# A change to a kernel

A Trainium2 kernel in raw Bass for eight cores. Each change is traced through the code before it is run; then its result is given, and at the end why.

## The inputs

From the reference program:

~~~python
kernel_name = 'mk_seq_preln_d1_jaxref_1024_cc2df4'
def setup_inputs(seed: int = 0):
    np.random.seed(seed)
    _w = jnp.asarray
    def _L0_attn_setup():
        import jax, jax.numpy as jnp
        import numpy as np
        N_EMBD = 1024
        N_HEAD = 16
        HEAD_SIZE = 64
        LN_EPS = 0.001
        key = jax.random.key(seed)
        ks = jax.random.split(key, 7)
        B, S, D, H, E = (4, 2048, N_EMBD, N_HEAD, HEAD_SIZE)
        x = jax.random.normal(ks[0], (B, S, D), dtype=jnp.float32)
        scale = 1.0 / np.sqrt(D)
        Wq = jax.random.normal(ks[1], (H, D, E), dtype=jnp.float32) * scale
        Wk = jax.random.normal(ks[2], (H, D, E), dtype=jnp.float32) * scale
        Wv = jax.random.normal(ks[3], (H, D, E), dtype=jnp.float32) * scale
        Wo = jax.random.normal(ks[4], (H * E, D), dtype=jnp.float32) * scale
        gamma = jnp.ones((D,), dtype=jnp.float32)
        beta = jnp.zeros((D,), dtype=jnp.float32)
        return {'x': x, 'Wq': Wq, 'Wk': Wk, 'Wv': Wv, 'Wo': Wo, 'gamma': gamma, 'beta': beta}
    _L0_attn_in = _L0_attn_setup()
    def _L0_ffn_setup():
        import jax, jax.numpy as jnp
        import numpy as np
        DIM = 1024
        HIDDEN = 3072
        SCALE = 1.0 / 127.0
        def _dequant(w_int, dtype):
            return w_int.astype(dtype) * jnp.asarray(SCALE, dtype)
        key = jax.random.key(seed)
        k_x, k_g, k_u, k_d = jax.random.split(key, 4)
        x = jax.random.normal(k_x, (4, 2048, DIM), dtype=jnp.float32)
        w_gate = jax.random.randint(k_g, (HIDDEN, DIM), -127, 128, dtype=jnp.int32)
        w_up = jax.random.randint(k_u, (HIDDEN, DIM), -127, 128, dtype=jnp.int32)
        w_down = jax.random.randint(k_d, (DIM, HIDDEN), -127, 128, dtype=jnp.int32)
        return {'x': x, 'w_gate': w_gate, 'w_up': w_up, 'w_down': w_down}
    _L0_ffn_in = _L0_ffn_setup()
    _d = {
        "L0_attn_x": _L0_attn_in["x"],
        "L0_attn_Wq": _L0_attn_in["Wq"],
        "L0_attn_Wk": _L0_attn_in["Wk"],
        "L0_attn_Wv": _L0_attn_in["Wv"],
        "L0_attn_Wo": _L0_attn_in["Wo"],
        "L0_attn_gamma": _L0_attn_in["gamma"],
        "L0_attn_beta": _L0_attn_in["beta"],
        "L0_ffn_w_gate": _L0_ffn_in["w_gate"],
        "L0_ffn_w_up": _L0_ffn_in["w_up"],
        "L0_ffn_w_down": _L0_ffn_in["w_down"],
    }
    _x0 = _d["L0_attn_x"]
    _d["L0_attn_x"] = jax.random.normal(jax.random.fold_in(jax.random.key(seed), 1), (16, 2048, 1024), dtype=_x0.dtype)
    del _x0
    return _d
~~~

## The kernel

This version passes the check below.

~~~python
import numpy as np
import concourse.bass as bass
import concourse.mybir as mybir
from concourse.alu_op_type import AluOpType
from concourse.bass_utils import run_bass_kernel_spmd
from collections import namedtuple
from contextlib import ExitStack
F32 = mybir.dt.float32
BF16 = mybir.dt.bfloat16
I32 = mybir.dt.int32
ACT = mybir.ActivationFunctionType
AX = mybir.AxisListType
ALU = AluOpType
NCORE = 8
B_TOT = 16
SEQ = 2048
D = 1024
NHC = 24
NCH = 8
LN_EPS_PRE = 1e-5
LN_EPS_3 = 1e-3
QRING = 8
ARING = 16
NPB = 4
FILL = [(x[:-1], int(x[-1])) for x in """q4 q5 q6 q7 k4 nq1 b0 b1 k5 b2 b3 k6 b4 b5 k7 b6 b7 v4 nk1 w0 w1
v5 v6 s1 v7 t0 t1 t2 t3 w2 w3 q0 q1 q2 q3 w4 w5 k0 nq0 k1 k2 k3 w6 w7 v0 nk0 v1 v2 s0 v3""".split()]
TICKS = {"q": 8, "k": 8, "v": 8, "w": 8, "b": 1, "nq": 1, "nk": 1, "t": 4, "s": 1}
LN1_STAT = {("w", 3): (2, 0), ("k", 1): (2, 1), ("q", 5): (1, 2), ("b", 7): (1, 3)}
LN1_R = {("q", 0): (2, 0), ("k", 2): (2, 1), ("q", 6): (1, 2), ("v", 4): (1, 3)}
LN1_Z = {("q", 1): (2, 0), ("k", 3): (2, 1), ("q", 7): (1, 2), ("nk", 1): (1, 3)}
LN3_A = {("v", 5): 0, ("q", 0): 1, ("k", 0): 2, ("w", 7): 3}
LN3_R = {("v", 5): 0, ("q", 1): 1, ("nq", 0): 2, ("w", 7): 3}
LN3_X = {("v", 7): 0, ("q", 2): 1, ("k", 1): 2, ("v", 0): 3}
LN2_S0 = {("t", 0): 0, ("q", 3): 1, ("k", 2): 2, ("v", 1): 3}
LN2_S1 = {("t", 1): 0, ("w", 4): 1, ("k", 3): 2, ("v", 2): 3}
LN2_R = {("t", 2): 0, ("w", 5): 1, ("w", 6): 2, ("s", 0): 3}
LN2_Z = {("t", 3): 0, ("k", 0): 1, ("w", 7): 2, ("v", 3): 3}
SEMS = """d_cf d_gb d_cb d_ce d_xin d_xr0 d_xr1 d_xr2 d_x1s0 d_x1s1 d_x1s2 d_z2s d_wo d_zi0 d_zi1
d_wd0 d_wd1 d_wd2 d_xf0 d_xf1 d_xf2 d_o0 d_o1 d_o2 ex sc av mk anc sln inv fmm fed fea sq bnd st1
rln r1 zd st3 r3 xb vs vx st2 r2 z2d tmm tev gmm umm silu hm dmm oadd""".split()
Sems = namedtuple("Sems", SEMS)
class Tally(dict):
    def __call__(self, name, k=1):
        self[name] = self.get(name, 0) + k
        return self[name]
    def now(self, name):
        return self.get(name, 0)
def ntiles(g):
    return 4 * (g % 4) + 4
def width(g, tau):
    j = tau - 4 * (g % 4)
    return (512, 0) if j <= 0 else (512 - 128 * j, 128 * j)
def first_step(g):
    return sum(8 * ntiles(c) for c in range(g))
NSTEP = first_step(NCH)
NDUO = NSTEP // 2
TILE_OF = [(g, pr, tau) for g in range(NCH) for pr in range(8) for tau in range(ntiles(g))]
def chunk_of(g, kind, i):
    if kind in ("b", "w"):
        return g - 1
    if kind == "t":
        return g + 1
    if kind in ("q", "k", "v"):
        return g if i >= 4 else g + 1
    return g if i == 1 else g + 1
def here(g, kind, i):
    return 0 <= chunk_of(g, kind, i) < NCH
def normed(g):
    return 1 <= g <= NCH
def portions(g):
    items = [(k, i, TICKS[k]) for k, i in FILL]
    if g < 0 or g >= NCH:
        return [[(k, i, 0, n) for k, i, n in items]]
    steps = [width(g, tau)[0] + 100 for _ in range(8) for tau in range(ntiles(g))]
    total, every = sum(n for _, _, n in items), sum(steps)
    out, done, at, pos, before = [], 0, 0, 0, 0
    for m in range(0, len(steps), 2):
        done += steps[m] + steps[m + 1]
        goal = -(-total * done // every)
        duo = []
        while at < len(items) and goal > before + pos:
            k, i, n = items[at]
            take = min(n - pos, goal - before - pos)
            duo.append((k, i, pos, pos + take))
            pos += take
            if pos == n:
                at, pos, before = at + 1, 0, before + n
        out.append(duo)
    return out
PORTIONS = {g: portions(g) for g in range(-1, NCH + 1)}
def ended(g, m):
    return [(kind, i) for kind, i, lo, hi in PORTIONS[g][m] if hi == TICKS[kind]]
def on_act(g, kind):
    return kind in ("q", "k", "v") and (g < 0 or g % 4 < 2 or (g % 4 == 2 and kind == "v"))
GROUPS = [(g, k, i) for g in range(-1, NCH + 1) for k, i in FILL if here(g, k, i)]
GROUP_NO = {key: f + 1 for f, key in enumerate(GROUPS)}
EMPTIED = [(0, 0)]
for _g, _k, _i in GROUPS:
    _d, _a = EMPTIED[-1]
    EMPTIED.append((_d, _a + 1) if on_act(_g, _k) else (_d + 1, _a))
def kent(seq, c, p):
    if seq == 0:
        return c * 8 + p
    return ((0, 1, 8, 9, 16, 17, 24, 25), (2, 3, 4, 5, 6, 7, 10, 11),
            (12, 13, 14, 15, 18, 19, 20, 21), (22, 23, 26, 27, 28, 29, 30, 31))[c][p]
def vent(seq, t, half):
    if seq == 0:
        return half * 16 + t
    if half == 0:
        return t if t < 4 else t + 4
    return 4 + t if t < 4 else 16 + t
def seq_of(c, kind, i):
    return 16 * c + 8 * (i // 4) + (4 if kind == "k" else 0) + i % 4
def norm_no(c, kind, i):
    return 4 * c + 2 * i + (1 if kind == "nk" else 0)
NORMS = sorted(((norm_no(chunk_of(g, k, i), k, i), (g, k, i)) for g, k, i in GROUPS if k in ("nq", "nk")))
def build_program():
    nc = bass.Bass("TRN2", target_bir_lowering=False, dynamic_dma_scratch_size=8192)
    dx = nc.dram_tensor("x", [2 * SEQ, D], F32, kind="ExternalInput")
    dwq = nc.dram_tensor("wq", [8, 128, D], F32, kind="ExternalInput")
    dwk = nc.dram_tensor("wk", [8, 128, D], F32, kind="ExternalInput")
    dwv = nc.dram_tensor("wv", [8, 128, D], F32, kind="ExternalInput")
    dwo = nc.dram_tensor("wo", [8, 128, D], F32, kind="ExternalInput")
    dwg = nc.dram_tensor("wg", [NHC, 128, D], I32, kind="ExternalInput")
    dwu = nc.dram_tensor("wu", [NHC, 128, D], I32, kind="ExternalInput")
    dwd = nc.dram_tensor("wd", [NHC, 128, D], I32, kind="ExternalInput")
    dgb = nc.dram_tensor("gb", [128, 2 * D], F32, kind="ExternalInput")
    dcb = nc.dram_tensor("cb", [128, 1384], F32, kind="ExternalInput")
    dcf = nc.dram_tensor("cf", [128, 138], F32, kind="ExternalInput")
    dx1 = nc.dram_tensor("x1", [2 * SEQ, D], F32, kind="Internal")
    dz2 = nc.dram_tensor("z2", [2 * SEQ, D], BF16, kind="Internal")
    dout = nc.dram_tensor("o", [2 * SEQ, D], F32, kind="ExternalOutput")
    base = 8320
    def at(name, shape, dtype, offset):
        return nc.alloc_sbuf_tensor_at(name, shape, dtype, offset=base + offset)
    wq = at("wq_s", [128, 8, 8, 128], BF16, 0)
    wk = at("wk_s", [128, 8, 8, 128], BF16, 16384)
    wv = at("wv_s", [128, 2, 8, 512], BF16, 32768)
    wo = at("wo_s", [128, 8, D], BF16, 49152)
    kb = at("kb", [128, 32, 512], BF16, 65536)
    vb = at("vb", [128, 32, 512], BF16, 98304)
    zt = at("zt", [128, 8, 512], BF16, 131072)
    qb = at("qb", [128, QRING, 512], BF16, 139264)
    an = at("an", [128, ARING, 512], BF16, 147456)
    gam = at("gam", [128, D], F32, 163840)
    bet = at("bet", [128, D], F32, 167936)
    xin = at("xin", [128, D], F32, 172032)
    zb = at("zb", [128, 4, D], BF16, 176128)
    xr = [at("xr%d" % i, [128, D], F32, 184320 + 4096 * i) for i in range(3)]
    yb = at("yb", [128, D], F32, 196608)
    z2b = at("z2b", [128, D], BF16, 200704)
    pb = [at("pb%d" % i, [128, 2, 512], BF16, 202752 + 2048 * i) for i in range(NPB)]
    inv = at("inv", [128, 512], BF16, 210944)
    sqb = at("sqb", [128, 4, 512], BF16, 211968)
    cb = at("cb_s", [128, 1384], BF16, 217088)
    cf = at("cf_s", [128, 138], F32, 219872)
    small = at("small", [128, 118], F32, 220448)
    spots = ([2048 * i for i in (0, 1, 2, 3, 8, 9, 10, 11, 16, 17, 18, 19)]
             + [2048 * i for i in (4, 5, 6, 7, 12, 13, 14, 15, 20, 21, 22, 23)] + [131072 + 2048 * i for i in range(4)]
             + [65536 + 1024 * e for e in (0, 8, 2, 4, 12, 14, 22, 26)]
             + [98304 + 1024 * e for e in (0, 2, 8, 10, 12, 14, 16, 18)]
             + [65536 + 1024 * e for e in (16, 24, 6, 10, 18, 20, 28, 30)]
             + [98304 + 1024 * e for e in (4, 6, 20, 22, 24, 26, 28, 30)]
             + [139264 + 2048 * i for i in range(4)] + [49152 + 2048 * i for i in range(8)])
    fw = [at("fw%d" % i, [128, D], BF16, spots[i]) for i in range(72)]
    wg, wu, wd = fw[0:48:2], fw[1:48:2], fw[48:72]
    hb = at("hb", [128, NHC, 512], BF16, 147456)
    z2t = [at("z2t%d" % i, [128, 8, 512], BF16, 172032 + 8192 * i) for i in range(2)]
    xf = [at("xf%d" % i, [128, D], F32, 188416 + 4096 * i) for i in range(3)]
    sg = [at("sg%d" % i, [128, 512], F32, 200704 + 2048 * i) for i in range(2)]
    zi = [at("zi%d" % i, [128, D], BF16, 204800 + 2048 * i) for i in range(2)]
    mask = cb[:, 0:128]
    ident = cb[:, 128:256]
    heads32 = cb[:, 256:288]
    head_a = cf[:, 134:138]
    head_b = cf[:, 0:4]
    neg16 = cf[:, 4:132]
    eps1 = cf[:, 132:133]
    eps3 = cf[:, 133:134]
    lnt = [[small[:, 2 * k + i:2 * k + i + 1] for i in range(2)] for k in range(3)]
    r3s = [small[:, 6 + i:7 + i] for i in range(2)]
    r2s = [small[:, 8 + i:9 + i] for i in range(2)]
    mv3 = [small[:, 10 + 2 * i:12 + 2 * i] for i in range(2)]
    mv2 = [small[:, 14 + 2 * i:16 + 2 * i] for i in range(2)]
    mv1 = [small[:, 18 + 2 * i:20 + 2 * i] for i in range(4)]
    qm = small[:, 26:28]
    km = small[:, 28:30]
    kn = small[:, 30:32]
    b2 = small[:, 32:34]
    bias = [small[:, 34 + 8 * i:42 + 8 * i] for i in range(2)]
    bexp = small[:, 50:66]
    r1s = [small[:, 66 + i:67 + i] for i in range(16)]
    bns = [small[:, 82 + 12 * k:94 + 12 * k] for k in range(3)]
    def onesw(pr):
        return cb[:, 295 - pr:359 - pr]
    def esel(pr):
        return cb[:, 360 + 128 * pr:488 + 128 * pr]
    def qent(g, p):
        return (8 * g + p) % QRING
    def aent(g, p):
        return (8 * g + p) % ARING
    def xbuf(c, i):
        return (xin, xr[0], xr[1], xr[2])[i] if c == 0 else xin
    def rows(dram, c, i):
        t = 4 * c + i
        return dram[128 * t:128 * t + 128, :]
    with ExitStack() as stack:
        ent = stack.enter_context
        s01 = ent(nc.psum_tensor("s01", [128, 2, 512], F32))
        s23 = ent(nc.psum_tensor("s23", [128, 2, 512], F32))
        p4 = ent(nc.psum_tensor("p4", [128, 512], F32))
        p5 = ent(nc.psum_tensor("p5", [128, 512], F32))
        p6 = ent(nc.psum_tensor("p6", [128, 512], F32))
        p7 = ent(nc.psum_tensor("p7", [128, 512], F32))
        spair = [s01, s23]
        fbank = [p6, p7]
        gbank = [s01[:, 0, :], s01[:, 1, :]]
        ubank = [s23[:, 0, :], s23[:, 1, :]]
        dbank = [p4, p5]
        S = Sems(*[ent(nc.semaphore(name)) for name in SEMS])
        d_w = [ent(nc.semaphore("d_w%d" % i)) for i in range(24)]
        d_x0 = [ent(nc.semaphore("d_x0_%d" % i)) for i in range(4)]
        d_xr = [S.d_xr0, S.d_xr1, S.d_xr2]
        d_x1s = [S.d_x1s0, S.d_x1s1, S.d_x1s2]
        d_zi = [S.d_zi0, S.d_zi1]
        d_wd = [S.d_wd0, S.d_wd1, S.d_wd2]
        d_xf = [S.d_xf0, S.d_xf1, S.d_xf2]
        d_o = [S.d_o0, S.d_o1, S.d_o2]
        with nc.Block() as blk0:
            every = list(S) + d_w + d_x0
            @blk0.vector
            def _(v0):
                for sem in every[0::4]:
                    v0.sem_clear(sem)
            @blk0.scalar
            def _(a0):
                for sem in every[1::4]:
                    a0.sem_clear(sem)
            @blk0.sync
            def _(y0):
                for sem in every[2::4]:
                    y0.sem_clear(sem)
            @blk0.gpsimd
            def _(g0):
                for sem in every[3::4]:
                    g0.sem_clear(sem)
        block = ent(nc.Block())
        @block.tensor
        def _(pe):
            n = Tally()
            pe.wait_ge(S.d_cf, 16)
            pe.wait_ge(S.d_cb, 16)
            def emptied(f):
                if on_act(*GROUPS[f - 1][:2]):
                    pe.wait_ge(S.fea, EMPTIED[f][1])
                else:
                    pe.wait_ge(S.fed, EMPTIED[f][0])
            def all_emptied(f):
                pe.wait_ge(S.fed, EMPTIED[f][0])
                if EMPTIED[f][1]:
                    pe.wait_ge(S.fea, EMPTIED[f][1])
            def project(w_of, rhs_of, lo, hi, bank):
                for dc in range(lo, hi):
                    for h in range(2):
                        r = slice(64 * h, 64 * h + 64)
                        last = pe.matmul(bank[r, :], w_of(dc)[:, r], rhs_of(dc), start=(dc == 0),
                                         stop=(dc == 7), tile_position=(0, 64 * h),
                                         skip_group_check=True)
                if hi == 8:
                    last.then_inc(S.fmm, 1)
            def fill(g, kind, i, lo, hi):
                if not here(g, kind, i):
                    return
                f = GROUP_NO[g, kind, i]
                if lo == 0 and f > 2:
                    emptied(f - 2)
                bank = fbank[f % 2]
                if kind in ("q", "k"):
                    w = wq if kind == "q" else wk
                    if lo == 0 and g <= 0 and chunk_of(g, kind, i) == 0:
                        pe.wait_ge(d_w[i + (8 if kind == "k" else 0)], 16)
                    if lo == 0 and (kind, i) == ("q", 0):
                        all_emptied(GROUP_NO[g, "t", 3])
                    project(lambda dc: w[:, i, dc, :], lambda dc: zt[:, dc, :], lo, hi, bank)
                elif kind == "v":
                    half, t = divmod(i, 4)
                    if lo == 0 and g <= 0 and chunk_of(g, kind, i) == 0:
                        for j in range(4):
                            pe.wait_ge(d_w[16 + 4 * half + j], 16)
                    project(lambda dc: zt[:, dc, 128 * t:128 * t + 128],
                            lambda dc: wv[:, half, dc, :], lo, hi, bank)
                elif kind == "w":
                    t, half = divmod(i, 2)
                    if lo == 0 and i == 0:
                        all_emptied(GROUP_NO[g, "b", 7])
                        if g == 1:
                            pe.wait_ge(S.d_wo, 128)
                    project(lambda p: an[:, aent(g - 1, p), 128 * t:128 * t + 128],
                            lambda p: wo[:, p, 512 * half:512 * half + 512], lo, hi, bank)
                elif kind == "b":
                    if i == 0:
                        pe.wait_ge(S.inv, g)
                        if g == 1:
                            pe.wait_ge(S.d_ce, 16)
                    for h in range(2):
                        r = slice(64 * h, 64 * h + 64)
                        last = pe.matmul(bank[r, :], esel(i)[:, r], inv[:], start=True, stop=True,
                                         tile_position=(0, 64 * h), skip_group_check=True)
                    last.then_inc(S.fmm, 1)
                elif kind in ("nq", "nk"):
                    pe.wait_ge(S.sq, 4 * norm_no(chunk_of(g, kind, i), kind, i) + 4)
                    for j in range(4):
                        last = pe.matmul(bank[32 * j:32 * j + 32, :], heads32, sqb[:, j, :], start=True,
                                         stop=True, tile_position=(0, 32 * j), skip_group_check=True)
                    last.then_inc(S.fmm, 1)
                elif kind == "s":
                    pe.wait_ge(S.vs, n("vs", 4 if chunk_of(g, kind, i) % 4 else 3))
                    pe.matmul(bank[:, 0:8], neg16, bexp[:, 8 * i:8 * i + 8], start=True,
                              stop=True).then_inc(S.fmm, 1)
                elif kind == "t":
                    if lo == 0:
                        pe.wait_ge(S.zd, 4 * (g + 1) + i + 1)
                    tb = bank[:].bitcast(BF16)
                    for dc in range(2 * lo, 2 * hi):
                        last = pe.transpose(tb[:, 128 * dc:128 * dc + 128],
                                            zb[:, i, 128 * dc:128 * dc + 128], ident)
                    if hi == 4:
                        last.then_inc(S.fmm, 1)
            def scores(step):
                g, pr, tau = TILE_OF[step]
                w, off = width(g, tau)
                if step == first_step(g):
                    all_emptied(GROUP_NO[g - 1, "v", 3])
                elif (pr, tau) == (4, 0):
                    all_emptied(GROUP_NO[g, "v", 7])
                if step >= 2:
                    pe.wait_ge(S.ex, step - 1)
                ke, qe, c = kent(g // 4, tau // 4, pr), qent(g, pr), 128 * (tau % 4)
                for h in range(2):
                    r = slice(64 * h, 64 * h + 64)
                    last = pe.matmul(spair[step % 2][:, h, 0:w], kb[r, ke, c:c + 128],
                                     qb[r, qe, off:off + w], start=True, stop=True,
                                     tile_position=(64 * h, 0), skip_group_check=True)
                last.then_inc(S.sc, 1)
            def values(t):
                g, pr, tau = TILE_OF[t]
                w, off = width(g, tau)
                pe.wait_ge(S.ex, t + 1)
                if tau >= 4 * (g % 4):
                    pe.wait_ge(S.mk, n("mk"))
                if tau == 0:
                    if t > 0:
                        pe.wait_ge(S.anc, 8 * g + pr)
                    if pr == 0 and g > 0:
                        pe.wait_ge(S.inv, g)
                end = tau == ntiles(g) - 1
                ve = vent(g // 4, tau, pr // 4)
                for h in range(2):
                    r = slice(64 * h, 64 * h + 64)
                    hc = 128 * (pr % 4) + 64 * h
                    pe.matmul(p4[r, off:off + w], vb[:, ve, hc:hc + 64], pb[t % NPB][:, h, 0:w],
                              start=(tau == 0), stop=end, tile_position=(0, 64 * h),
                              skip_group_check=True)
                for h in range(2):
                    r = slice(64 * h, 64 * h + 64)
                    last = pe.matmul(p5[r, off:off + w], onesw(pr), pb[t % NPB][:, h, 0:w],
                                     start=(pr == 0 and tau == 0), stop=(pr == 7 and end),
                                     tile_position=(0, 64 * h), skip_group_check=True)
                last.then_inc(S.av, 1)
            for kind, i, lo, hi in PORTIONS[-1][0]:
                fill(-1, kind, i, lo, hi)
            for g in range(NCH):
                for m, portion in enumerate(PORTIONS[g]):
                    step = first_step(g) + 2 * m
                    scores(step)
                    scores(step + 1)
                    for kind, i, lo, hi in portion:
                        fill(g, kind, i, lo, hi)
                    if step >= 2:
                        values(step - 2)
                        values(step - 1)
            for t in range(NSTEP - 2, NSTEP):
                values(t)
            for kind, i, lo, hi in PORTIONS[NCH][0]:
                fill(NCH, kind, i, lo, hi)
            def turn(c, i):
                pe.wait_ge(d_zi[i % 2], n("zi%d" % (i % 2), 16))
                if n("turn") > 2:
                    pe.wait_ge(S.tev, n.now("turn") - 2)
                elif n.now("turn") == 1:
                    all_emptied(len(GROUPS))
                tb = fbank[i % 2][:].bitcast(BF16)
                for dc in range(8):
                    last = pe.transpose(tb[:, 128 * dc:128 * dc + 128],
                                        zi[i % 2][:, 128 * dc:128 * dc + 128], ident)
                last.then_inc(S.tmm, 1)
            for i in range(4):
                turn(0, i)
            for c in range(NCH):
                pe.wait_ge(S.tev, 4 * (c + 1))
                for hc in range(NHC):
                    if c == 0:
                        pe.wait_ge(d_w[hc], 48)
                    if n("gate") > 2:
                        pe.wait_ge(S.silu, n.now("gate") - 2)
                    for dc in range(8):
                        last = pe.matmul(gbank[hc % 2], wg[hc][:, 128 * dc:128 * dc + 128],
                                         z2t[c % 2][:, dc, :], start=(dc == 0), stop=(dc == 7))
                    last.then_inc(S.gmm, 1)
                    if n.now("gate") > 2:
                        pe.wait_ge(S.hm, n.now("gate") - 2)
                    for dc in range(8):
                        last = pe.matmul(ubank[hc % 2], wu[hc][:, 128 * dc:128 * dc + 128],
                                         z2t[c % 2][:, dc, :], start=(dc == 0), stop=(dc == 7))
                    last.then_inc(S.umm, 1)
                for j in range(8):
                    t, half = divmod(j, 2)
                    if n("down") > 2:
                        pe.wait_ge(S.oadd, n.now("down") - 2)
                    for hc in range(NHC):
                        if j == 0:
                            pe.wait_ge(S.hm, NHC * c + hc + 1)
                            if c == 0 and hc % 8 == 0:
                                pe.wait_ge(d_wd[hc // 8], 128)
                        last = pe.matmul(dbank[j % 2][:], hb[:, hc, 128 * t:128 * t + 128],
                                         wd[hc][:, 512 * half:512 * half + 512], start=(hc == 0),
                                         stop=(hc == NHC - 1))
                    last.then_inc(S.dmm, 1)
                    if half == 1 and c + 1 < NCH:
                        turn(c + 1, t)
        @block.vector
        def _(v):
            n = Tally()
            v.wait_ge(S.d_cf, 16)
            def norm_stats(src, parts, half):
                st = v.bn_stats(parts[:, 6 * half:6 * half + 6], src[:, 512 * half:512 * half + 512])
                if half == 1:
                    st.then_inc(S.bnd, 1)
                    n("bnd")
            def norm_sums(parts, mv, done):
                v.wait_ge(S.bnd, n.now("bnd"))
                v.bn_aggr(mv, parts).then_inc(done, 1)
            def stats1(c, i):
                t = 4 * c + i
                if c == 0:
                    v.wait_ge(d_x0[i], 16)
                else:
                    v.wait_ge(S.d_xin, 16 * (t - 3))
                if t > 0:
                    v.wait_ge(S.st1, t)
                for half in range(2):
                    norm_stats(xbuf(c, i), bns[0], half)
                norm_sums(bns[0], mv1[t % 4], S.st1)
            def z_of(c, i):
                t = 4 * c + i
                v.wait_ge(S.r1, t + 1)
                if c > 0:
                    v.wait_ge(S.fmm, GROUP_NO[c - 2, "t", i])
                v.tensor_scalar(zb[:, i, :], xbuf(c, i)[:], mv1[t % 4][:, 0:1], r1s[t % 16],
                                ALU.subtract, ALU.mult).then_inc(S.zd, 1)
            def evac(g, kind, i):
                f = GROUP_NO[g, kind, i]
                c = chunk_of(g, kind, i)
                bank = fbank[f % 2]
                v.wait_ge(S.fmm, f)
                if kind == "q":
                    v.tensor_copy(qb[:, qent(c, i), :], bank[:]).then_inc(S.fed, 1)
                elif kind == "k":
                    v.tensor_copy(kb[:, kent(c // 4, c % 4, i), :], bank[:]).then_inc(S.fed, 1)
                elif kind == "v":
                    half, t = divmod(i, 4)
                    v.tensor_copy(vb[:, vent(c // 4, 4 * (c % 4) + t, half), :],
                                  bank[:]).then_inc(S.fed, 1)
                elif kind == "t":
                    v.tensor_copy(zt[:, :, 128 * i:128 * i + 128],
                                  bank[:].bitcast(BF16).rearrange("p (d t) -> p d t", d=8)
                                  ).then_inc(S.fed, 1)
                elif kind == "b":
                    a = an[:, aent(g - 1, i), :]
                    if i == 0:
                        v.wait_ge(S.anc, 8 * g)
                    v.tensor_tensor(a, a, bank[:], ALU.mult).then_inc(S.fed, 1)
                elif kind == "w":
                    half = i % 2
                    t = 4 * (g - 1) + i // 2
                    cols = slice(512 * half, 512 * half + 512)
                    if half == 0:
                        v.wait_ge(d_xr[t % 3], 16 * (t // 3 + 1))
                        if t > 0:
                            v.wait_ge(S.vx, 2 * t)
                            v.wait_ge(S.st3, t)
                    v.scalar_tensor_tensor(yb[:, cols], xr[t % 3][:, cols], r1s[t % 16], bank[:],
                                           ALU.mult, ALU.add).then_inc(S.fed, 1)
                    v.wait_ge(S.fed, EMPTIED[f][0])
                    norm_stats(yb, bns[1], half)
                    if half == 1:
                        norm_sums(bns[1], mv3[t % 2], S.st3)
                elif kind == "nq":
                    v.tensor_reduce(qm[:, i:i + 1], bank[:], AX.X, ALU.max).then_inc(S.fed, 1)
                elif kind == "nk":
                    j = slice(i, i + 1)
                    kk = kn if c % 4 else km
                    v.tensor_reduce(kk[:, j], bank[:], AX.X, ALU.max).then_inc(S.fed, 1)
                    v.wait_ge(S.fed, EMPTIED[f][0])
                    if c % 4:
                        v.tensor_tensor(km[:, j], km[:, j], kn[:, j], ALU.max).then_inc(S.vs, 1)
                        v.wait_ge(S.vs, n("vs"))
                    v.tensor_tensor(b2[:, j], qm[:, j], km[:, j], ALU.add).then_inc(S.vs, 1)
                    v.wait_ge(S.vs, n("vs"))
                    for h, head in enumerate((head_a, head_b)):
                        v.tensor_scalar(bexp[:, 8 * i + 4 * h:8 * i + 4 * h + 4], head, b2[:, j], None,
                                        ALU.mult).then_inc(S.vs, 1)
                    n("vs", 2)
                elif kind == "s":
                    v.tensor_reduce(bias[c % 2][:, 4 * i:4 * i + 4],
                                    bank[:, 0:8].rearrange("p (h c) -> p c h", h=2),
                                    AX.X, ALU.min).then_inc(S.fed, 1)
            def after(g, kind, i):
                key = (kind, i)
                if here(g, kind, i) and not on_act(g, kind):
                    evac(g, kind, i)
                if normed(g):
                    if key in LN3_A:
                        t = 4 * (g - 1) + LN3_A[key]
                        if t == 0:
                            v.wait_ge(S.d_gb, 32)
                        v.wait_ge(S.st3, t + 1)
                        v.scalar_tensor_tensor(yb[:], yb[:], mv3[t % 2][:, 0:1], gam[:], ALU.subtract,
                                               ALU.mult).then_inc(S.vx, 1)
                        n("vx")
                    if key in LN3_X:
                        t = 4 * (g - 1) + LN3_X[key]
                        v.wait_ge(S.r3, t + 1)
                        v.wait_ge(S.xb, t + 1)
                        v.wait_ge(S.vx, n.now("vx"))
                        v.scalar_tensor_tensor(xr[t % 3][:], yb[:], r3s[t % 2], xr[t % 3][:], ALU.mult,
                                               ALU.add).then_inc(S.vx, 1)
                        n("vx")
                    if key in LN2_S0:
                        t = 4 * (g - 1) + LN2_S0[key]
                        v.wait_ge(S.vx, 2 * (t + 1))
                        if t > 0:
                            v.wait_ge(S.st2, t)
                        norm_stats(xr[t % 3], bns[2], 0)
                    if key in LN2_S1:
                        t = 4 * (g - 1) + LN2_S1[key]
                        norm_stats(xr[t % 3], bns[2], 1)
                        norm_sums(bns[2], mv2[t % 2], S.st2)
                    if key in LN2_Z:
                        t = 4 * (g - 1) + LN2_Z[key]
                        v.wait_ge(S.r2, t + 1)
                        if t > 0:
                            v.wait_ge(S.d_z2s, 16 * t)
                        v.tensor_scalar(z2b[:], xr[t % 3][:], mv2[t % 2][:, 0:1], r2s[t % 2],
                                        ALU.subtract, ALU.mult).then_inc(S.z2d, 1)
                if key in LN1_STAT:
                    d, j = LN1_STAT[key]
                    if 1 <= g + d < NCH:
                        stats1(g + d, j)
                if key in LN1_Z:
                    d, j = LN1_Z[key]
                    if 1 <= g + d < NCH:
                        z_of(g + d, j)
            stats1(0, 0)
            for i in range(1, 4):
                stats1(0, i)
                z_of(0, i - 1)
            z_of(0, 3)
            for kind, i in ended(-1, 0):
                after(-1, kind, i)
            v.wait_ge(S.d_cb, 16)
            for m in range(NDUO + 2):
                if m >= 2:
                    t = 2 * m - 3
                    g, pr, tau = TILE_OF[t]
                    if tau == ntiles(g) - 1:
                        v.wait_ge(S.av, t + 1)
                        v.tensor_copy(an[:, aent(g, pr), :], p4[:]).then_inc(S.anc, 1)
                for t in (2 * m - 2, 2 * m - 1):
                    if 0 <= t < NSTEP:
                        g, pr, tau = TILE_OF[t]
                        if tau >= 4 * (g % 4):
                            v.wait_ge(S.ex, t + 1)
                            p = pb[t % NPB][:, :, 0:128]
                            v.tensor_tensor(p, p, mask.unsqueeze(1).broadcast_to([128, 2, 128]),
                                            ALU.mult).then_inc(S.mk, 1)
                if m < NDUO:
                    g = TILE_OF[2 * m][0]
                    for kind, i in ended(g, m - first_step(g) // 2):
                        after(g, kind, i)
            for kind, i in ended(NCH, 0):
                after(NCH, kind, i)
            for c in range(NCH):
                for hc in range(NHC):
                    v.wait_ge(S.silu, NHC * c + hc + 1)
                    v.wait_ge(S.umm, NHC * c + hc + 1)
                    if hc == 0 and c:
                        v.wait_ge(S.dmm, 8 * c)
                    elif hc == 0:
                        v.wait_ge(S.z2d, 4 * NCH)
                    v.tensor_tensor(hb[:, hc, :], sg[hc % 2][:], ubank[hc % 2],
                                    ALU.mult).then_inc(S.hm, 1)
                for j in range(8):
                    t, half = divmod(j, 2)
                    x = n("xf") - 1 if half == 0 else n.now("xf") - 1
                    if half == 0:
                        v.wait_ge(d_xf[x % 3], 16 * (x // 3 + 1))
                    v.wait_ge(S.dmm, 8 * c + j + 1)
                    y = xf[x % 3][:, 512 * half:512 * half + 512]
                    v.scalar_tensor_tensor(y, dbank[j % 2][:], 1.0 / (127.0 * 127.0), y, ALU.mult,
                                           ALU.add).then_inc(S.oadd, 1)
        @block.scalar
        def _(a):
            n = Tally()
            a.wait_ge(S.d_cf, 16)
            a.activation(lnt[0][0], eps1, ACT.Ln).then_inc(S.rln, 1)
            a.wait_ge(S.rln, n("rln"))
            def rsqrt(out, var, tmp, eps, done):
                a.activation(tmp, var, ACT.Ln, bias=eps, scale=1.0).then_inc(S.rln, 1)
                a.wait_ge(S.rln, n("rln"))
                a.activation(out, tmp, ACT.Exp, scale=-0.5).then_inc(done, 1)
            def r1_of(c, i):
                t = 4 * c + i
                a.wait_ge(S.st1, t + 1)
                rsqrt(r1s[t % 16], mv1[t % 4][:, 1:2], lnt[0][t % 2], eps1, S.r1)
            def evac(g, kind, i):
                f = GROUP_NO[g, kind, i]
                bank = fbank[f % 2]
                a.wait_ge(S.fmm, f)
                c = chunk_of(g, kind, i)
                if kind == "q":
                    out = qb[:, qent(c, i), :]
                elif kind == "k":
                    out = kb[:, kent(c // 4, c % 4, i), :]
                else:
                    half, t = divmod(i, 4)
                    out = vb[:, vent(c // 4, 4 * (c % 4) + t, half), :]
                a.activation(out, bank[:], ACT.Copy).then_inc(S.fea, 1)
            def after(g, kind, i):
                key = (kind, i)
                if here(g, kind, i) and on_act(g, kind):
                    evac(g, kind, i)
                if normed(g) and key in LN3_R:
                    t = 4 * (g - 1) + LN3_R[key]
                    a.wait_ge(S.st3, t + 1)
                    rsqrt(r3s[t % 2], mv3[t % 2][:, 1:2], lnt[1][t % 2], eps3, S.r3)
                if normed(g) and key in LN2_R:
                    t = 4 * (g - 1) + LN2_R[key]
                    a.wait_ge(S.st2, t + 1)
                    rsqrt(r2s[t % 2], mv2[t % 2][:, 1:2], lnt[2][t % 2], eps1, S.r2)
                if key in LN1_R:
                    d, j = LN1_R[key]
                    if 1 <= g + d < NCH:
                        r1_of(g + d, j)
            for i in range(4):
                r1_of(0, i)
            for kind, i in ended(-1, 0):
                after(-1, kind, i)
            for m in range(NDUO + 2):
                t = 2 * m - 3
                if m >= 2 and TILE_OF[t][1:] == (7, ntiles(TILE_OF[t][0]) - 1):
                    g = TILE_OF[t][0]
                    a.wait_ge(S.av, t + 1)
                    a.activation(p5[:], p5[:], ACT.Ln).then_inc(S.sln, 1)
                    a.wait_ge(S.sln, g + 1)
                    if g > 0:
                        a.wait_ge(S.fmm, GROUP_NO[g, "b", 7])
                    a.activation(inv[:], p5[:], ACT.Exp, scale=-1.0).then_inc(S.inv, 1)
                for step in (2 * m, 2 * m + 1):
                    if step < NSTEP:
                        g, pr, tau = TILE_OF[step]
                        w, off = width(g, tau)
                        if step == first_step(g):
                            a.wait_ge(S.fed, EMPTIED[GROUP_NO[g - 1, "s", 0]][0])
                        elif (pr, tau) == (4, 0):
                            a.wait_ge(S.fed, EMPTIED[GROUP_NO[g, "s", 1]][0])
                        a.wait_ge(S.sc, step + 1)
                        if step >= NPB:
                            a.wait_ge(S.av, step - NPB + 1)
                        a.activation(pb[step % NPB][:, :, 0:w], spair[step % 2][:, :, 0:w], ACT.Exp,
                                     bias=bias[g % 2][:, pr:pr + 1], scale=0.125).then_inc(S.ex, 1)
                if m < NDUO:
                    g = TILE_OF[2 * m][0]
                    for kind, i in ended(g, m - first_step(g) // 2):
                        after(g, kind, i)
            for kind, i in ended(NCH, 0):
                after(NCH, kind, i)
            def turned(c, i):
                a.wait_ge(S.tmm, n("turn"))
                a.activation(z2t[c % 2][:, :, 128 * i:128 * i + 128],
                             fbank[i % 2][:].bitcast(BF16).rearrange("p (d t) -> p d t", d=8),
                             ACT.Copy).then_inc(S.tev, 1)
            a.wait_ge(S.z2d, 4 * NCH)
            for k in range(3):
                a.wait_ge(d_x1s[k], 16 * len(range(k, 4 * NCH, 3)))
            for i in range(4):
                turned(0, i)
            for c in range(NCH):
                for hc in range(NHC):
                    k = NHC * c + hc
                    a.wait_ge(S.gmm, k + 1)
                    if k >= 2:
                        a.wait_ge(S.hm, k - 1)
                    a.activation(sg[hc % 2][:], gbank[hc % 2], ACT.Silu,
                                 scale=1.0 / 127.0).then_inc(S.silu, 1)
                if c + 1 < NCH:
                    for i in range(4):
                        turned(c + 1, i)
        @block.gpsimd
        def _(g_):
            g_.dma_start(cb[:, 0:360], dcb[:, 0:360]).then_inc(S.d_cb, 16)
            def heads_of(w, i):
                return w[:, i, :, :].rearrange("p a b -> p (a b)")
            g_.wait_ge(d_x0[1], 16)
            for half in range(2):
                for i in range(4 * half, 4 * half + 4):
                    g_.dma_start(heads_of(wq, i), dwq[i, :, :]).then_inc(d_w[i], 16)
                for i in range(4 * half, 4 * half + 4):
                    g_.dma_start(heads_of(wk, i), dwk[i, :, :]).then_inc(d_w[8 + i], 16)
                for i in range(4):
                    g_.dma_start(wv[:, half, 2 * i:2 * i + 2, :].rearrange("p a b -> p (a b)"),
                                 dwv[4 * half + i, :, :]).then_inc(d_w[16 + 4 * half + i], 16)
            g_.dma_start(cb[:, 360:1384], dcb[:, 360:1384]).then_inc(S.d_ce, 16)
            for i in range(8):
                g_.dma_start(wo[:, i, :], dwo[i, :, :]).then_inc(S.d_wo, 16)
            def after(g, kind, i):
                if here(g, kind, i) and kind in ("q", "k"):
                    j = seq_of(chunk_of(g, kind, i), kind, i)
                    if j >= 4:
                        g_.wait_ge(S.fmm, GROUP_NO[NORMS[j // 4 - 1][1]])
                    f = GROUP_NO[g, kind, i]
                    if on_act(g, kind):
                        g_.wait_ge(S.fea, EMPTIED[f][1])
                    else:
                        g_.wait_ge(S.fed, EMPTIED[f][0])
                    c = chunk_of(g, kind, i)
                    src = qb[:, qent(c, i), :] if kind == "q" else kb[:, kent(c // 4, c % 4, i), :]
                    g_.tensor_tensor(sqb[:, i % 4, :], src, src, ALU.mult).then_inc(S.sq, 1)
                if normed(g) and kind == "w" and i % 2:
                    t = 4 * (g - 1) + i // 2
                    if t == 0:
                        g_.wait_ge(S.d_gb, 32)
                    g_.wait_ge(S.fed, EMPTIED[GROUP_NO[g, kind, i]][0])
                    g_.tensor_tensor(xr[t % 3][:], xr[t % 3][:], bet[:], ALU.add).then_inc(S.xb, 1)
            def ffn_weight(b):
                if b < 48:
                    src = dwu if b % 2 else dwg
                    g_.dma_start(fw[b][:], src[b // 2, :, :]).then_inc(d_w[b // 2], 16)
                else:
                    g_.dma_start(fw[b][:], dwd[b - 48, :, :]).then_inc(d_wd[(b - 48) // 8], 16)
            for g in range(-1, NCH):
                if g == 7:
                    g_.wait_ge(S.fmm, GROUP_NO[6, "v", 3])
                    for b in range(12):
                        ffn_weight(b)
                for m in range(len(PORTIONS[g])):
                    for kind, i in ended(g, m):
                        after(g, kind, i)
                        if g == 7 and (kind, i) == ("v", 7):
                            g_.wait_ge(S.fmm, GROUP_NO[7, "v", 7])
                            for b in range(12, 28):
                                ffn_weight(b)
                    if g == 7 and m == 2 * ntiles(7):
                        g_.wait_ge(S.av, first_step(7) + 4 * ntiles(7))
                        for b in range(28, 44):
                            ffn_weight(b)
            g_.wait_ge(S.av, NSTEP)
            for b in range(44, 64):
                ffn_weight(b)
            for kind, i in ended(NCH, 0):
                after(NCH, kind, i)
            g_.wait_ge(S.fmm, GROUP_NO[NCH, "w", 7])
            for b in range(64, 72):
                ffn_weight(b)
        @block.sync
        def _(y):
            n = Tally()
            y.dma_start(cf[:], dcf[:, :]).then_inc(S.d_cf, 16)
            for i in range(4):
                y.dma_start(xbuf(0, i)[:], rows(dx, 0, i)).then_inc(d_x0[i], 16)
            def load_x(t):
                y.wait_ge(S.zd, 1 if t == 4 else t)
                if t < 4 * NCH:
                    y.dma_start(xin[:], rows(dx, 0, t)).then_inc(S.d_xin, 16)
            def load_xr(t):
                if t < 4 * NCH:
                    y.dma_start(xr[t % 3][:], rows(dx, 0, t)).then_inc(d_xr[t % 3], 16)
            load_x(4)
            y.wait_ge(S.zd, 4)
            for t in range(3):
                load_xr(t)
            for k in range(2):
                y.dma_start((gam, bet)[k][:], dgb[:, D * k:D * k + D]).then_inc(S.d_gb, 16)
            for g in range(-1, NCH + 1):
                for m in range(len(PORTIONS[g])):
                    for key in ended(g, m):
                        if normed(g) and key in LN3_X:
                            t = 4 * (g - 1) + LN3_X[key]
                            y.wait_ge(S.vx, 2 * (t + 1))
                            y.dma_start(rows(dx1, 0, t), xr[t % 3][:]).then_inc(d_x1s[t % 3], 16)
                        if normed(g) and key in LN2_Z:
                            t = 4 * (g - 1) + LN2_Z[key]
                            y.wait_ge(S.z2d, t + 1)
                            y.dma_start(rows(dz2, 0, t), z2b[:]).then_inc(S.d_z2s, 16)
                            y.wait_ge(d_x1s[t % 3], 16 * (t // 3 + 1))
                            load_xr(t + 3)
                        if key in LN1_Z:
                            d, j = LN1_Z[key]
                            if 1 <= g + d < NCH:
                                load_x(4 * (g + d) + j + 1)
            def load_zi(u):
                if u >= 2:
                    y.wait_ge(S.tmm, u - 1)
                if u < 4 * NCH:
                    y.dma_start(zi[u % 2][:], rows(dz2, 0, u)).then_inc(d_zi[u % 2], 16)
            def load_xf(u):
                if u < 4 * NCH:
                    y.dma_start(xf[u % 3][:], rows(dx1, 0, u)).then_inc(d_xf[u % 3], 16)
            y.wait_ge(S.d_z2s, 16 * 4 * NCH)
            for u in range(4):
                load_zi(u)
            for u in range(3):
                load_xf(u)
            for u in range(4 * NCH):
                if u + 4 < 4 * NCH:
                    load_zi(u + 4)
                y.wait_ge(S.oadd, 2 * (u + 1))
                y.dma_start(rows(dout, 0, u), xf[u % 3][:]).then_inc(d_o[u % 3], 16)
                if u + 3 < 4 * NCH:
                    y.wait_ge(d_o[u % 3], 16 * (u // 3 + 1))
                    load_xf(u + 3)
            for k in range(3):
                y.wait_ge(d_o[k], 16 * len(range(k, 4 * NCH, 3)))
    return nc
_NC_CACHE = [None]
def _host_inputs(inputs):
    x = np.asarray(inputs["L0_attn_x"], dtype=np.float32)
    m = {}
    def by_pair(w):
        w = np.asarray(w, dtype=np.float32).reshape(8, 2, 8, 128, 64)
        return np.ascontiguousarray(w.transpose(0, 3, 2, 1, 4).reshape(8, 128, D))
    m["wq"] = by_pair(inputs["L0_attn_Wq"])
    m["wk"] = by_pair(inputs["L0_attn_Wk"])
    wv = np.asarray(inputs["L0_attn_Wv"], dtype=np.float32).reshape(2, 8, 4, 2, 128, 64)
    m["wv"] = np.ascontiguousarray(wv.transpose(0, 2, 4, 3, 1, 5).reshape(8, 128, D))
    m["wo"] = np.ascontiguousarray(np.asarray(inputs["L0_attn_Wo"], dtype=np.float32).reshape(8, 128, D))
    gam = np.asarray(inputs["L0_attn_gamma"], dtype=np.float32)
    bet = np.asarray(inputs["L0_attn_beta"], dtype=np.float32)
    m["gb"] = np.ascontiguousarray(np.broadcast_to(np.concatenate([gam, bet])[None, :], (128, 2 * D)))
    def by_hidden(w):
        w = np.asarray(w).reshape(NHC, 128, 8, 128)
        return np.ascontiguousarray(w.transpose(0, 3, 2, 1).reshape(NHC, 128, D))
    m["wg"] = by_hidden(inputs["L0_ffn_w_gate"])
    m["wu"] = by_hidden(inputs["L0_ffn_w_up"])
    m["wd"] = np.ascontiguousarray(np.asarray(inputs["L0_ffn_w_down"]).T.reshape(NHC, 128, D))
    cbv = np.zeros((128, 1384), dtype=np.float32)
    cbv[:, 0:128] = np.triu(np.ones((128, 128), dtype=np.float32))
    cbv[:, 128:256] = np.eye(128, dtype=np.float32)
    cbv[0:64, 256:272] = 1.0
    cbv[64:128, 272:288] = 1.0
    cbv[:, 295] = 1.0
    cbv[:, 303:360] = 1.0
    for pr in range(8):
        cbv[pr, 360 + 128 * pr:424 + 128 * pr] = 1.0
        cbv[64 + pr, 424 + 128 * pr:488 + 128 * pr] = 1.0
    m["cb"] = cbv
    cfv = np.zeros((128, 138), dtype=np.float32)
    for j in range(4):
        cfv[32 * j, 134 + j] = 1.0
        cfv[32 * j + 16, j] = 1.0
    cfv[:, 4:132] = -1.0 / 16.0
    cfv[:, 132] = LN_EPS_PRE
    cfv[:, 133] = LN_EPS_3
    m["cf"] = cfv
    per_core_x = [np.ascontiguousarray(x[2 * c:2 * c + 2].reshape(2 * SEQ, D)) for c in range(NCORE)]
    return m, per_core_x
def kernel(**inputs):
    m, per_core_x = _host_inputs(inputs)
    if _NC_CACHE[0] is None:
        _NC_CACHE[0] = build_program()
    nc = _NC_CACHE[0]
    in_maps = []
    for c in range(NCORE):
        im = dict(m)
        im["x"] = per_core_x[c]
        in_maps.append(im)
    res = run_bass_kernel_spmd(nc, in_maps, core_ids=list(range(NCORE)))
    out = np.empty((B_TOT, SEQ, D), dtype=np.float32)
    for c in range(NCORE):
        out[2 * c:2 * c + 2] = res.results[c]["o"].reshape(2, SEQ, D)
    return out
~~~

## The check

Each version is built for the chip and then run in the instruction-level simulator with its race detector on. The run must end, and the outputs must be finite and agree with the reference within bounds. A version can fail by a data race, a semaphore race, a deadlock, NaN or inf, wrong values, a read of memory that it has not written, or a refusal by the build. The simulator fills memory that was never written with NaN and refuses most reads of bytes that still belong to an earlier tile.

## Change 1, to the kernel above

~~~diff
--- before.py
+++ after.py
@@ -22,19 +22,19 @@
 QRING = 8
 ARING = 16
 NPB = 4
-FILL = [(x[:-1], int(x[-1])) for x in """q4 q5 q6 q7 k4 nq1 b0 b1 k5 b2 b3 k6 b4 b5 k7 b6 b7 v4 nk1 w0 w1
-v5 v6 s1 v7 t0 t1 t2 t3 w2 w3 q0 q1 q2 q3 w4 w5 k0 nq0 k1 k2 k3 w6 w7 v0 nk0 v1 v2 s0 v3""".split()]
+FILL = [(x[:-1], int(x[-1])) for x in """q4 q5 q6 q7 b0 k4 nq1 k5 b1 k6 b2 k7 b3 v4 nk1 v5 b4 v6 b5 v7 s1
+t0 b6 t1 b7 t2 t3 w0 w1 q0 q1 w2 w3 q2 q3 k0 w4 w5 nq0 k1 k2 k3 w6 w7 v0 nk0 v1 v2 s0 v3""".split()]
 TICKS = {"q": 8, "k": 8, "v": 8, "w": 8, "b": 1, "nq": 1, "nk": 1, "t": 4, "s": 1}
-LN1_STAT = {("w", 3): (2, 0), ("k", 1): (2, 1), ("q", 5): (1, 2), ("b", 7): (1, 3)}
-LN1_R = {("q", 0): (2, 0), ("k", 2): (2, 1), ("q", 6): (1, 2), ("v", 4): (1, 3)}
-LN1_Z = {("q", 1): (2, 0), ("k", 3): (2, 1), ("q", 7): (1, 2), ("nk", 1): (1, 3)}
-LN3_A = {("v", 5): 0, ("q", 0): 1, ("k", 0): 2, ("w", 7): 3}
-LN3_R = {("v", 5): 0, ("q", 1): 1, ("nq", 0): 2, ("w", 7): 3}
-LN3_X = {("v", 7): 0, ("q", 2): 1, ("k", 1): 2, ("v", 0): 3}
-LN2_S0 = {("t", 0): 0, ("q", 3): 1, ("k", 2): 2, ("v", 1): 3}
-LN2_S1 = {("t", 1): 0, ("w", 4): 1, ("k", 3): 2, ("v", 2): 3}
-LN2_R = {("t", 2): 0, ("w", 5): 1, ("w", 6): 2, ("s", 0): 3}
-LN2_Z = {("t", 3): 0, ("k", 0): 1, ("w", 7): 2, ("v", 3): 3}
+LN1_STAT = {("q", 3): (2, 0), ("k", 3): (2, 1), ("q", 5): (1, 2), ("k", 6): (1, 3)}
+LN1_R = {("k", 0): (2, 0), ("w", 6): (2, 1), ("q", 6): (1, 2), ("k", 7): (1, 3)}
+LN1_Z = {("w", 4): (2, 0), ("w", 7): (2, 1), ("q", 7): (1, 2), ("v", 4): (1, 3)}
+LN3_A = {("q", 0): 0, ("q", 2): 1, ("nq", 0): 2, ("v", 0): 3}
+LN3_R = {("q", 0): 0, ("q", 2): 1, ("nq", 0): 2, ("v", 0): 3}
+LN3_X = {("q", 1): 0, ("q", 3): 1, ("k", 1): 2, ("v", 1): 3}
+LN2_S0 = {("w", 2): 0, ("k", 0): 1, ("k", 2): 2, ("v", 2): 3}
+LN2_S1 = {("w", 3): 0, ("w", 4): 1, ("k", 3): 2, ("s", 0): 3}
+LN2_R = {("w", 3): 0, ("w", 4): 1, ("k", 3): 2, ("s", 0): 3}
+LN2_Z = {("q", 2): 0, ("w", 5): 1, ("w", 6): 2, ("v", 3): 3}
 SEMS = """d_cf d_gb d_cb d_ce d_xin d_xr0 d_xr1 d_xr2 d_x1s0 d_x1s1 d_x1s2 d_z2s d_wo d_zi0 d_zi1
 d_wd0 d_wd1 d_wd2 d_xf0 d_xf1 d_xf2 d_o0 d_o1 d_o2 ex sc av mk anc sln inv fmm fed fea sq bnd st1
 rln r1 zd st3 r3 xb vs vx st2 r2 z2d tmm tev gmm umm silu hm dmm oadd""".split()
@@ -67,8 +67,10 @@
     return 0 <= chunk_of(g, kind, i) < NCH
 def normed(g):
     return 1 <= g <= NCH
+def ticks(g, kind, i):
+    return TICKS[kind] if here(g, kind, i) else min(2, TICKS[kind])
 def portions(g):
-    items = [(k, i, TICKS[k]) for k, i in FILL]
+    items = [(k, i, ticks(g, k, i)) for k, i in FILL]
     if g < 0 or g >= NCH:
         return [[(k, i, 0, n) for k, i, n in items]]
     steps = [width(g, tau)[0] + 100 for _ in range(8) for tau in range(ntiles(g))]
@@ -85,11 +87,13 @@
             pos += take
             if pos == n:
                 at, pos, before = at + 1, 0, before + n
+                if n == 1 and m + 2 < len(steps):
+                    break
         out.append(duo)
     return out
 PORTIONS = {g: portions(g) for g in range(-1, NCH + 1)}
 def ended(g, m):
-    return [(kind, i) for kind, i, lo, hi in PORTIONS[g][m] if hi == TICKS[kind]]
+    return [(kind, i) for kind, i, lo, hi in PORTIONS[g][m] if hi == ticks(g, kind, i)]
 def on_act(g, kind):
     return kind in ("q", "k", "v") and (g < 0 or g % 4 < 2 or (g % 4 == 2 and kind == "v"))
 GROUPS = [(g, k, i) for g in range(-1, NCH + 1) for k, i in FILL if here(g, k, i)]
~~~

### Trace

1. The diff in order.
 - `FILL` is reordered: the `b` items spread out among `k` and `v`, `w0 w1` move behind `t3`, and `t0`..`t3` interleave with `b6 b7`.
 - The `LN1_*`, `LN3_*` and `LN2_*` tables get new keys. They touch `xin`, `zb`, `yb`, `xr`, `z2b`, `mv*`, `r*s` and `st1 r1 zd st3 r3 vx st2 r2 z2d`.
 - The new `ticks(g, kind, i)` gives absent items `min(2, TICKS[kind])`. `portions` and `ended` now use it.
 - `portions` breaks out of a duo after finishing a one-tick item, except in the last duo.

2. `FILL` and `b0`. PE waits `pe.wait_ge(S.inv, g)` at `b0`. ACT produces that `inv` in the second duo of chunk g, after `values` of the last two steps of g-1, which PE issues at the end of the first duo. Could `b0` land in the first duo? It is tick 33. The largest first portion is at g=4: steps 612+484=1096 of 13440, so the goal is ceil(286*1096/13440)=24. `b0` is therefore in duo 1 or later. DVE copies `anc` at the top of that same iteration, before `ended`. This closes.

3. `inv` reuse. ACT rewrites `inv` only after `a.wait_ge(S.fmm, GROUP_NO[g, "b", 7])`. `b7` is still inside chunk g, so the wait can be met.

4. `zt`. The `t0` evacuation overwrites `zt` columns that `q4..v7` of chunk g read. `v7` stands before `t0`, and DVE waits `v.wait_ge(S.fmm, f)` for `t0`. PE matmuls complete in program order by the Trainium skill's page on TensorE, so the readers are finished. `q0` waits `all_emptied(GROUP_NO[g, "t", 3])`. Nothing races here.

5. LN1 keys. The order is stat `q3`, R `k0`, Z `w4`; stat `k3`, R `w6`, Z `w7`; then in the next g stat `q5`, R `q6`, Z `q7`; stat `k6`, R `k7`, Z `v4`. Each Z precedes the next stat, which suits the single `xin` buffer. Z at `w4` waits for `t0` of the same g, which is earlier; Z at `q7` and `v4` precede `t2` and `t3`. At g=-1 the absent `w4` and `w7` still appear in `ended`, because both sides use `ticks`.

6. LN3 and LN2 keys. Tile 0: `w1`, A/R `q0`, X `q1`, S0 `w2`, S1/R `w3`, Z `q2`. Tile 1: `w3`, A/R `q2`, X `q3`, S0 `k0`, S1/R `w4`, Z `w5`. Tile 2: `w5`, A/R `nq0`, X `k1`, S0 `k2`, S1/R `k3`, Z `w6`. Tile 3: `w7`, A/R `v0`, X `v1`, S0 `v2`, S1/R `s0`, Z `v3`.
 `v.wait_ge(S.vx, 2 * t)` at each even `w` follows the previous X: `w2` after `q1`, `w4` after `q3`, `w6` after `k1`. `xr` for tile 3 is reloaded after Z of tile 0 at `q2`, ahead of `w6`. The order holds.

7. `ticks` and the totals. Full ticks: q, k, v, w 64 each, b 8, nq and nk 2 each, t 16, s 2, which makes 286. At g=0 `w` is absent, giving 16 instead of 64, so 238. At g=7, `chunk_of` gives 8 for `q0..q3`, `k0..k3`, `v0..v3` and `t0..t3`, so each of these counts 2. Then q=k=v=32+8=40, w=64, b=8, nq=nk=2, t=8, s=2, and the total is 206.

8. The mid-chunk deadline. In `scores`, `elif (pr, tau) == (4, 0): all_emptied(GROUP_NO[g, "v", 7])`. ACT likewise waits on `EMPTIED[GROUP_NO[g, "s", 1]][0]` at that step. Pair 4 begins at local step 4*ntiles, the first step of duo 2*ntiles. PE issues `scores(step)` before that duo's fills. So is `v7` fully placed in duos 0 .. 2*ntiles-1 for every g?

9. Prefix counts in the new `FILL`: q4..q7 32, b0 33, k4 41, nq1 42, k5 50, b1 51, k6 59, b2 60, k7 68, b3 69, v4 77, nk1 78, v5 86, b4 87, v6 95, b5 96, v7 104, s1 105. All eight pairs have the same step costs, so at the end of duo 2*ntiles-1 `done` is exactly half of `every` and the goal is ceil(total/2).
 - g=0: goal 119, above 105.
 - g=1..6: goal 143, above 105. The one-item break can delay, but only to the next duo, and there are 38 ticks to spare.
 - g=7: goal 206/2 = 103, below 104.

10. g=7, ntiles=16, by hand. Duo 31 ends with goal 103. After `b5` the count is 96, so at most 7 of the 8 ticks of `v7` can be taken: `take = min(n - pos, goal - before - pos)`. The break can only make it fewer. The last tick, `dc=7`, falls in duo 32 or later, and only there does `if hi == 8: last.then_inc(S.fmm, 1)` fire.

11. At duo 32 PE first runs `scores(first_step(7)+64)` with (pr, tau)=(4,0). `on_act(7, ...)` is false because 7%4=3, so `EMPTIED` for `v7` includes its own DVE evacuation. PE waits for that `fed` value. DVE's evacuation waits `v.wait_ge(S.fmm, f)` with `f` of `v7`. That increment belongs to a matmul that stands later in PE's own stream. Could any other increment reach the `fed` count? DVE increments `fed` once per evacuated group, in group order, so none can. PE waits for itself through DVE.

12. Before this change the g=7 total was 286 with goal 143. The old prefix through `v7` was q 32, k 32, v 32, b 8, nq and nk 2, w 16, s 1 = 123, so the wait was met. The shrunken padding at g=7 is what moves the halfway mark ahead of `v7`.

13. Remaining place: GpSimd at g=7, m=32 waits `S.av`, and its weight loads after `v7` wait on `fmm`. Both only join the stall; they create no earlier fault.

14. Weighing: the reordered norm and buffer traffic closes on its waits. The stall in chunk 7 is fixed by the counts 103 and 104 and happens on every schedule. The forecast is that all engines stop at the fifth head pair of the last chunk.

Verdict before the run: it deadlocks (chance of passing: 4 in 100).

### Result

The version deadlocked.

~~~text
DeadlockException: Deadlock detected!
simulate(): machine quiescent with 5 timeline(s) still parked — deadlock:
  Core 0: DVE waits for PE, PE waits for ACT, ACT waits for DVE.
  Core 0: DVE is stuck at I-16666 (EventSemaphore, just before kernel.py:582): av (Sem126) is 14 and must be >= 16. PE I-893 (Matmult, kernel.py:370) would add 1, but comes 33 instructions after I-860, where PE is stuck; 625 more instructions would add to it.
  Core 0: PE is stuck at I-860 (EventSemaphore, just before kernel.py:345): fea (Sem133) is 21 and must be >= 24. ACT I-19761 (Activation, kernel.py:642) would add 1, but comes 8 instructions after I-19753, where ACT is stuck; 102 more instructions would add to it.
  Core 0: ACT is stuck at I-19753 (EventSemaphore, just before kernel.py:684): fed (Sem132) is 9 and must be >= 10. DVE I-16677 (TensorReduce, kernel.py:519) would add 1, but comes 11 instructions after I-16666, where DVE is stuck; 266 more instructions would add to it.
  Core 0: SP is stuck at I-23461 (EventSemaphore, just before kernel.py:788): zd (Sem139) is 8 and must be >= 9. DVE I-16710 (TensorScalarPtr, kernel.py:463) would add 1, but comes 44 instructions after I-16666, where DVE is stuck; 23 more instructions would add to it.
  Core 0: PL is stuck at I-22961 (EventSemaphore, just before kernel.py:742): fea (Sem133) is 21 and must be >= 25. ACT I-19761 (Activation, kernel.py:642) would add 1, but comes 8 instructions after I-19753, where ACT is stuck; 102 more instructions would add to it.
~~~

## Trying a fix

The message shows chunk 0. ACT needs `s1` (`fed` 10, at 9) before the exponential of step 16. PE needs `v7` (`fea` 24, at 21) before its scores. DVE waits for `av` 16, which PE posts later. The new `break` ends a duo at every one-tick item. From duo 2 on, the items `b0 nq1 b1 b2 b3 nk1` fill duos 2 to 7, so `v7` and `s1` land in duo 10 but `v7` is due by duo 7. Step 9 misses that these delays add up. Chunk 4 also has 16 duos and stops at `b4` in duo 7. Chunk 7 has the separate shortfall of steps 9 to 11. A repair must lift the break in 32-step chunks and, with this `FILL` and these waits, give chunk 7 a half goal of at least 104, the count through `v7`. Padding of three ticks gives 222/2 = 111 and keeps the shrinking.

~~~diff
--- before.py
+++ after.py
@@ -69,5 +69,5 @@
     return 1 <= g <= NCH
 def ticks(g, kind, i):
-    return TICKS[kind] if here(g, kind, i) else min(2, TICKS[kind])
+    return TICKS[kind] if here(g, kind, i) else min(3, TICKS[kind])
 def portions(g):
     items = [(k, i, ticks(g, k, i)) for k, i in FILL]
@@ -88,5 +88,5 @@
             if pos == n:
                 at, pos, before = at + 1, 0, before + n
-                if n == 1 and m + 2 < len(steps):
+                if n == 1 and len(steps) > 32 and m + 2 < len(steps):
                     break
         out.append(duo)
~~~

Without breaks, the half goals are 123 in chunk 0 and 143 in chunk 4, both above 105. Chunk 1 keeps its breaks and reaches `s1` in duo 11 of the 16 allowed; chunk 7 reaches it in duo 29 of 32. `q0` still ends after the halfway mark, at 137 against 123 in chunk 0, so the `qb` entries are free. `b0` in chunk 4 stays in duo 1. The remaining risk is a hidden fault in the reordered norm tables, whose waits appear to close. Chance of passing: 86 in 100.

The patched version passed the check.

The run confirms that the patched version ends and agrees with the reference; it was not run on a chip. The patch cures both shortfalls by placement and adds no wait. It gives up the break in chunks 0 and 4 and a little of the padding's shrinking. Neither hunk was tested alone, so the padding hunk is not proven. "at every one-tick item" is too wide: `m + 2 < len(steps)` exempts a chunk's last duo. "A repair must lift the break" is too strict: an earlier place for `v7` and `s1` in `FILL` could meet the same deadline with the break kept.

## Why change 1 failed

The rule comes from the code: a wait never ends when the work that meets it depends on instructions that stand later in the waiting engine's own stream. Before the change no duo gave up quota, so the position kept pace with the goal: 143 at halfway against 123 through `v7`. A chip would hang too: the Trainium skill's page on debugging hangs lists unsatisfiable semaphore waits as a cause.

The trace in hindsight. The outcome was forecast rightly, by a wrong cause: the run stops in chunk 0 through the break, not in chunk 7 through padding. Step 9 counts its prefixes and goals correctly, but its "The one-item break can delay, but only to the next duo" is false: the delays add up. After duo 7 the prefix is 78 in g=0 and 87 in g=4, so "38 ticks to spare" is false for g=4, and the goal of 119 for g=0 closes nothing. Step 14's "the fifth head pair of the last chunk" is false: it is the first chunk's. Steps 8 and 11 had the right wait. Steps 7 and 10 recount correctly (206, 103 below 104): a second fault at g=7, which no run reached. The patched version does not have it, since its halfway goal there is 111.

To carry over. When a change to a work scheduler ends a slot early, run the slots by hand for every chunk that differs in length or in padding, the shortest first, and compare the position reached, not the quota, with each wait that expects an item by a fixed slot.
